# A change to a kernel

A Trainium2 kernel in Tile for eight cores. Each change is traced through the code before it is run; then its result is given, and at the end why.

## The inputs

From the reference program:

~~~python
kernel_name = 'mk_adaln_ffn_d2_seqx_r8_5d6784'
~~~

The reference program's inputs, by name, type and shape, before any split over the cores:

~~~text
x: bfloat16 [128, 32, 512]
cond_128: bfloat16 [128, 128]
fside_S_0: bfloat16 [32]
L0_cond_W0: bfloat16 [128, 128]
L0_cond_b0: bfloat16 [128]
L0_cond_W1: bfloat16 [128, 128]
L0_cond_b1: bfloat16 [128]
L0_cond_W2: bfloat16 [128, 8]
L0_cond_b2: bfloat16 [8]
L0_cond_weight: bfloat16 [8, 32, 32, 1]
L0_cond_bias_k: bfloat16 [8, 32]
L0_ffn_W_up: bfloat16 [512, 512]
L0_ffn_gate_w: bfloat16 [4, 512]
L0_ffn_expert_bias: bfloat16 [4]
L0_ffn_lora_A: bfloat16 [4, 8, 512]
L0_ffn_lora_B: bfloat16 [4, 512, 8]
L1_cond_weight: bfloat16 [32, 8, 9]
L1_cond_c_weight: bfloat16 [32, 128]
L1_ffn_W_base: bfloat16 [512, 512]
L1_ffn_b_base: bfloat16 [512]
L1_ffn_W_gate: bfloat16 [8, 512]
L1_ffn_A: bfloat16 [8, 16, 512]
L1_ffn_B: bfloat16 [8, 512, 16]
~~~

## The kernel

This version passes the check below.

~~~python
import ml_dtypes
import numpy as np
import concourse.libnrt as libnrt
from concourse import mybir
BF = mybir.dt.bfloat16
F32 = mybir.dt.float32
ALU = mybir.AluOpType
ACTF = mybir.ActivationFunctionType
AX = mybir.AxisListType
PE, DVE, ACT, POOL, SP = (
    mybir.EngineType.PE,
    mybir.EngineType.DVE,
    mybir.EngineType.Activation,
    mybir.EngineType.Pool,
    mybir.EngineType.SP,
)
BANKS = [0, 1, 2, 3, 4, 5, 6, 7, 2, 1, 3, 4, 5, 6, 7, 4, 3, 5, 6, 1, 7, 3, 4, 6, 5, 7, 1, 3, 2, 4, 6, 7, 3, 1, 2, 6, 4, 5, 7, 2, 1, 3, 4, 6, 5, 7, 1, 2, 3, 1, 2, 7, 4, 6, 3, 5, 1, 2, 1, 5, 2, 7, 4]
CONVS = (1, 2, 1)
CONV_OF = (0, 1, 1, 3)
CONV_LEN = (1, 2, 2, 1)
VIA_X = ()
VIA_O = ()
PIECES = [(0, 0, (0, 64)), (0, 0, (64, 128)), (0, 1, (0, 128)), (1, 0, (0, 128)), (1, 1, (0, 128)), (2, 0, (0, 128)), (2, 1, (0, 128)), (3, 0, (0, 128)), (3, 1, (0, 64)), (3, 1, (64, 128))]
ORDER = """
spin512 spin512 spin512 spin256 spin256 spin256 spin256 spin128 uT condT condTc uTc0:D rsW spin256 spin256
h1mm uTc1:A GU0 h1 W1f GU1 spin256 spin256 spin256 spin128 h2mm spin128 xT1 W2f h2 lgmm xTc1:A xT0 nm th
xTc0:D spin256 spin128 XWa1 den bkz wk4_0:A rec wk4_1:P XWa0 ex rs sT att XWb0 attlo wk4_2:P w36c:D wk4_3:D
attT sTc:A rs36 XG0 attTc XWc0:D xT2 rs36c:A XGc0:A aggmm0 rsWc xTc2:D lT aggmm1 agg0 lTc:A aggbmm GL XG1 agg1
ccwT XWb1 aggb ccwTc GS XGc1:A Z0 aggc2 XWc1:A xT3 aggc0 zs0 zmb Z1 xTc3:A zx0 XWa2 zm0 wd zs1 zT0 zx1 XG2
ctxmm M0 zTc0:D zm1 aggc3 ctxc D0 cwT XGc2:A aggc1 zT1 Z2 x1_0 XWb2 zs2 x1b0:P C0_0 zTc1:D XWc2:A zx2 C0_1 zm2
C0_2 C0_3 zT2 XG3 M1 y2_0_0:A y2_0_3:D y2_0_2:A D1 y2_0_1:D zTc2:A M2 XGc3:D y1_0_0 D2 x1_1 XWa3 Z3 y1_0_1
x1b1:P hg0_0 x1_2 hg0_1 XWb3 m8_0 zs3 C1_0 nb0 x1b2:P mk0 XWc3:A zx3 C1_1 zm3 u0 C1_2 rt0 zT3 C1_3 hw0 zTc3:A
hwT0 M3 y2_1_1:A y2_1_0:D D3 y2_1_2:A y2_1_3:D Ba0 hTc0:A y1_1_0 y2_2_3:A y2_2_0:A Bb0 x1_3 y2_2_1:A y2_2_2:A
OD0 y1_1_1 hg1_0 o0_0 hg1_1 C3_0 m8_1 mk1 Ba1 nb1 o0_1 u1 Bb1 rt1 hw1 y1_2_0 hwT1 C3_1 C3_2 hTc1:D hg2_0
y1_2_1 OD1 hg2_1 o1_0 C3_3 m8_2 nb2 mk2 o1_1 u2 rt2 hw2 Ba2 y2_3_0:A y2_3_1:D y2_3_2:A y2_3_3:D hwT2 Bb2
hTc2:A y1_3_0 OD2 y1_3_1 hg3_0 o2_0 spin256 hg3_1 Ba3 m8_3 mk3 Bb3 nb3 o2_1 u3 rt3 hw3 x1b3:D spin256 spin256
spin256 spin128 hwT3 hTc3:D spin256 spin256 spin128 OD3 o3_0 o3_1
"""
def input_shard_spec():
    batch = ("core_a", "core_b", "hbm")
    return {
        "x": (batch, None, None),
        "cond_128": (batch, None),
        "L0_ffn_W_up": (batch, None),
        "L0_ffn_lora_B": (None, batch, None),
        "L1_ffn_W_base": (batch, None),
        "L1_ffn_W_gate": (batch, None),
        "L1_ffn_A": (batch, None, None),
        "L1_ffn_B": (None, batch, None),
    }
def _constants():
    p = np.arange(128)
    ident = np.eye(128)
    gm = (p[:, None] % 32) // 8 == np.arange(4)[None, :]
    return np.concatenate([ident, gm], axis=1).astype(ml_dtypes.bfloat16)
def kernel(tc, ins, outs):
    nc = tc.nc
    out = outs[0]
    groups = [list(range(8))]
    def D(name):
        h = ins[name]
        return h[tuple(slice(None) for _ in h.shape)]
    table = nc.inline_tensor(_constants(), name="own_consts")
    with tc.sbuf_pool(name="w", bufs=1) as wp, tc.sbuf_pool(name="a", bufs=1) as ap, tc.psum_pool(
        name="ps", bufs=1
    ) as pp:
        osb = [wp.tile([128, 512], BF, name=f"osb{t}") for t in range(4)]
        recv = [wp.tile([128, 8, 256], BF, name=f"recv{n}") for n in range(len(PIECES))]
        cut = [(t, slice(*rows), slice(256 * c, 256 * c + 256)) for t, c, rows in PIECES]
        gathered = [wp.tile([128, 8, n], BF, name=f"gathered{k}") for k, n in enumerate((128, 128, 128, 328))]
        with tc.collective(
            replica_groups=groups, shared_outs=[r[:] for r in recv + gathered], sems=len(cut) + len(gathered)
        ) as cc:
            with tc.manual_schedule(engines={PE, ACT, DVE, POOL}):
                body(tc, nc, D, table, wp, ap, pp, osb, cc, gathered, cc.sems[len(cut) :])
            rows_of = out[:, :, :].rearrange("(r t i) c h -> t (i c) r h", r=8, t=4, i=4)
            for arm in tc.SwitchCoreId([POOL, SP], n=128):
                phys = int(arm)
                rank = arm.logical % 8
                root = libnrt.logical_to_physical_core_id(arm.logical - rank, 0)
                assert root // 8 == phys // 8
                if rank == 0:
                    total = 0
                    for r in range(1, 8):
                        src = libnrt.logical_to_physical_core_id(arm.logical + r, 0)
                        total += bin(libnrt.get_dma_mask_from_physical(src, phys)).count("1")
                    cc.wait_entry_barrier(synchronizes=[])
                    stored = set()
                    for n, (t, p, s) in enumerate(cut):
                        if t not in stored:
                            stored.add(t)
                            for c in (slice(0, 256), slice(256, 512)) if t == 0 else (slice(0, 512),):
                                nc.sync.dma_start(rows_of[t][:, 0, c], osb[t][:, c])
                        cc.wait_inc(cc.sems[n], total, acquire=[recv[n][p]])
                        nc.sync.dma_start(rows_of[t][p, 1:8, s], recv[n][p, 1:8, :])
                else:
                    mask = libnrt.get_dma_mask_from_physical(phys, root)
                    for n, (t, p, s) in enumerate(cut):
                        cc.remote_dma(
                            recv[n][p, rank, :],
                            osb[t][p, s],
                            remote_sem=cc.sems[n],
                            pid=root % 8,
                            routing_id=arm.pa.rid,
                            dma_engine_mask=mask,
                        )
def body(tc, nc, D, table, wp, ap, pp, osb, cc, gathered, gsems):
    te, ve, se, gp = nc.tensor, nc.vector, nc.scalar, nc.gpsimd
    def W(shape, dt, name):
        return wp.tile(shape, dt, name=name)
    banks = iter(BANKS)
    def bank(shape, dt=F32):
        n = next(banks)
        return pp.tile(shape, dt, name=f"bank{n}", offset=2048 * n)
    def tmp(shape, dt, name, bufs=2):
        return ap.tile(shape, dt, name=name, tag=name, bufs=bufs)
    cst = W([128, 132], BF, "cst")
    cond = W([128, 128], BF, "cond")
    W0, W1 = W([128, 128], BF, "W0"), W([128, 128], BF, "W1")
    W2 = W([128, 8], BF, "W2")
    b0, b1 = W([128, 1], BF, "b0"), W([128, 1], BF, "b1")
    b2 = W([128, 8], BF, "b2")
    wk = W([16, 32, 32], BF, "wk")
    bk = W([16, 32], BF, "bk")
    bkz = W([16, 640], BF, "bkz")
    x = [W([128, 2, 512], BF, f"x{h}") for h in range(2)]
    rows_u = W([128, 512], BF, "rows_u")
    rows_s = W([128, 512], BF, "rows_s")
    rows_l = W([128, 128], BF, "rows_l")
    eb = W([128, 36], BF, "eb")
    cw = W([128, 72], BF, "cw")
    ccw = W([128, 128], BF, "ccw")
    fs = W([128, 1], BF, "fs")
    bb = W([128, 512], BF, "bb")
    ones = W([128, 128], BF, "ones")
    ones = W([128, 128], BF, "ones")
    ve.memset(cond[:], 0.0)
    ve.memset(ones[:], 1.0)
    ve.memset(rows_u[64:128, :], 0.0)
    ve.memset(b2[:], 0.0)
    ve.memset(eb[:], 0.0)
    ve.memset(rows_l[:], 0.0)
    ve.memset(rows_s[64:128, :], 0.0)
    ve.memset(ccw[:], 0.0)
    ve.memset(bkz[:], 0.0)
    xv = D("x").rearrange("(t i) c h -> (i c) t h", t=4)
    wkv = D("L0_cond_weight").rearrange("k o i u -> k o (i u)").unsqueeze(0).to_broadcast([2, 8, 32, 32])
    sp = nc.sync
    sp.dma_start(cst[:], table[:, :])
    sp.dma_start(rows_u[0:64, :], D("L0_ffn_W_up"))
    sp.dma_start(cond[0:16, :], D("cond_128"))
    sp.dma_start(W0[:], D("L0_cond_W0"))
    sp.dma_start(W1[:], D("L0_cond_W1"))
    sp.dma_start(x[0][:], xv[:, 0:2, :])
    sp.dma_start(W2[:], D("L0_cond_W2"))
    sp.dma_start(wk[:], wkv)
    sp.dma_start(rows_s[81:113, :], D("L0_ffn_lora_A").rearrange("e r h -> (e r) h"))
    sp.dma_start(rows_s[113:117, :], D("L0_ffn_gate_w"))
    sp.dma_start(rows_s[0:64, :], D("L1_ffn_W_base"))
    sp.dma_start(rows_s[64:80, :], D("L1_ffn_A").rearrange("e r h -> (e r) h"))
    sp.dma_start(rows_s[80:81, :], D("L1_ffn_W_gate"))
    sp.dma_start(x[1][:], xv[:, 2:4, :])
    sp.dma_start(
        rows_l[0:64, 0:32].rearrange("p (e r) -> p e r", e=4), D("L0_ffn_lora_B").rearrange("e o r -> o e r")
    )
    sp.dma_start(rows_l[64:128, :].rearrange("p (e r) -> p e r", e=8), D("L1_ffn_B").rearrange("e o r -> o e r"))
    sp.dma_start(cw[:], D("L1_cond_weight").rearrange("o c k -> o (c k)").unsqueeze(0).to_broadcast([4, 32, 72]))
    sp.dma_start(ccw[0:32, :], D("L1_cond_c_weight"))
    sp.dma_start(bb[:], D("L1_ffn_b_base").unsqueeze(0).to_broadcast([128, 512]))
    gp.dma_start(b0[:], D("L0_cond_b0").unsqueeze(1))
    gp.dma_start(b1[:], D("L0_cond_b1").unsqueeze(1))
    gp.dma_start(b2[0:1, :], D("L0_cond_b2").unsqueeze(0))
    gp.dma_start(bk[:], D("L0_cond_bias_k").unsqueeze(0).to_broadcast([2, 8, 32]))
    gp.dma_start(eb[0:1, 32:36], D("L0_ffn_expert_bias").unsqueeze(0))
    gp.dma_start(fs[:], D("fside_S_0").unsqueeze(0).unsqueeze(2).to_broadcast([4, 32, 1]))
    ident = cst[:, 0:128]
    id16 = cst[0:16, 0:16]
    gm = cst[:, 128:132]
    half = W([128, 128], BF, "half")
    ve.memset(half[:], 0.5)
    h2 = W([128, 128], F32, "h2")
    ve.memset(h2[:], 0.0)
    att = W([128, 128], BF, "att")
    ve.memset(att[:], 0.0)
    attT = W([128, 16], BF, "attT")
    warm = W([1, 1], F32, "warm")
    se.activation(warm[:], ones[0:1, 0:1], ACTF.Gelu)
    agg32 = W([128, 4, 128], F32, "agg32")
    agg = W([128, 4, 128], BF, "agg")
    ve.memset(agg32[:], 0.0)
    x1p = []
    for n in CONVS:
        p = W([128, n, 640], BF, f"x1p{len(x1p)}")
        ve.memset(p[:, :, 0:4], 0.0)
        ve.memset(p[:, :, 516:520], 0.0)
        x1p += [(p[:, q, 4:516], p) for q in range(n)]
    wk4 = W([16, 32, 4, 32], BF, "wk4")
    W1f, W2f = W([128, 128], F32, "W1f"), W([128, 8], F32, "W2f")
    zm = [W([128, 128], BF, f"zm{t}") for t in range(4)]
    for t in range(4):
        ve.memset(zm[t][:], 0.0)
    xT = [W([128, 4, 128], BF, f"xT{t}") for t in range(4)]
    w36T = W([128, 4, 36], BF, "w36T")
    send_u = [W([128, 128], BF, f"send_u{h}") for h in range(2)]
    send_l, send_s = W([128, 128], BF, "send_l"), W([128, 328], BF, "send_s")
    all_u, all_l, all_s = gathered[0:2], gathered[2], gathered[3]
    ve.memset(send_s[:].rearrange("p (c o) -> p c o", c=4)[:, :, 81:82], 0.0)
    XW = [W([128, 512], BF, f"XW{t}") for t in range(4)]
    XG = [W([128, 36], F32, f"XG{t}") for t in range(4)]
    x1b = [W([128, 512], BF, f"x1b{t}") for t in range(4)]
    condT = W([128, 16], BF, "condT")
    h1 = W([128, 16], F32, "h1")
    nm, sm, rs = W([128, 1], F32, "nm"), W([128, 1], F32, "sm"), W([128, 1], F32, "rs")
    th, den, ex = W([128, 8], F32, "th0"), W([128, 8], F32, "den"), W([128, 8], F32, "ex")
    aggb = W([128, 4], F32, "aggb")
    rs36 = W([128, 36], F32, "rs36")
    rsw = W([128, 1], F32, "rsw")
    ccwT = W([128, 4, 32], BF, "ccwT")
    ctx = W([128, 16], F32, "ctx")
    wd = W([128, 9, 4, 8], BF, "wd")
    cwT = W([128, 9, 32], BF, "cwT")
    quarter = [slice(32 * i, 32 * i + 32) for i in range(4)]
    busy = bank([128, 512])
    P = {}
    steps = {}
    def step(*names):
        def add(f):
            for n in names:
                steps[n] = f
            return f
        return add
    def spin(cols):
        te.matmul(
            busy[:, 0:cols],
            ones[:],
            ones[:].unsqueeze(1).to_broadcast([128, cols // 128, 128]),
            start=True,
            stop=True,
        )
    def cp(eng, dst, src):
        (se.copy if eng == "A" else gp.tensor_copy if eng == "P" else ve.tensor_copy)(dst, src)
    @step("condT")
    def _():
        P["condT"] = bank([128, 16], BF)
        te.transpose(P["condT"][:], cond[:], cst[:, 0:16])
    @step("condTc")
    def _():
        ve.tensor_copy(condT[:], P["condT"][:])
    @step("h1mm")
    def _():
        P["h1"] = bank([128, 16])
        te.matmul(P["h1"][:], W0[:], condT[:], start=True, stop=True)
    @step("h1")
    def _():
        se.activation(h1[:], P["h1"][:], ACTF.Gelu, bias=b0[:])
    @step("W1f")
    def _():
        ve.tensor_copy(W1f[:], W1[:])
    @step("h2mm")
    def _():
        P["h2"] = bank([128, 16])
        te.matmul(P["h2"][:], W1f[:], h1[:], start=True, stop=True)
    @step("h2")
    def _():
        se.activation(h2[:, 0:16], P["h2"][:], ACTF.Gelu, bias=b1[:])
    @step("W2f")
    def _():
        se.mul(W2f[:], W2[:], 0.5)
    @step("lgmm")
    def _():
        P["lg"] = bank([128, 8])
        te.matmul(P["lg"][:], half[:], b2[:], start=True, stop=False)
        te.matmul(P["lg"][:], h2[:], W2f[:], start=False, stop=True)
    @step("nm")
    def _():
        ve.tensor_reduce(nm[:], P["lg"][:], op=ALU.max, axis=AX.X, negate=True)
    @step("th")
    def _():
        se.activation(th[:], P["lg"][:], ACTF.Tanh, bias=nm[:])
    @step("den")
    def _():
        ve.tensor_scalar(den[:], th[:], -1.0, 1.0, ALU.mult, ALU.add)
    @step("rec")
    def _():
        ve.reciprocal(den[:], den[:])
    @step("ex")
    def _():
        ve.scalar_tensor_tensor(ex[:], th[:], 1.0, den[:], ALU.add, ALU.mult, accum_out=sm[:])
    @step("rs")
    def _():
        ve.reciprocal(rs[:], sm[:])
    @step("att")
    def _():
        ve.tensor_scalar(att[:, 0:8], ex[:], rs[:], None, ALU.mult)
    @step("attlo")
    def _():
        ve.scalar_tensor_tensor(att[:, 8:16], ex[:], rs[:], att[:, 0:8], ALU.mult, ALU.subtract)
    @step("attT")
    def _():
        P["att"] = bank([128, 16], BF)
        te.transpose(P["att"][:], att[:], cst[:, 0:16])
    @step("attTc")
    def _():
        ve.tensor_copy(attT[:], P["att"][:])
    @step("wk4_0", "wk4_1", "wk4_2", "wk4_3")
    def _(n, e):
        o = slice(8 * int(n[-1]), 8 * int(n[-1]) + 8)
        cp(e, wk4[:, o], wk[:, o].unsqueeze(2).to_broadcast([16, 8, 4, 32]))
    @step("bkz")
    def _():
        gp.tensor_copy(
            bkz[:].rearrange("p (i q) -> p i q", q=160)[:, :, 0:32], bk[:].unsqueeze(1).to_broadcast([16, 4, 32])
        )
    @step("aggmm0", "aggmm1")
    def _(n):
        h = int(n[-1])
        P["pw", h] = bank([128, 16, 16])
        for o in range(16):
            te.matmul(
                P["pw", h][:, o, :], wk4[:, 16 * h + o].rearrange("p i c -> p (i c)"), attT[0:16, :], start=True, stop=True
            )
    @step("aggbmm")
    def _():
        P["pb"] = bank([128, 4])
        for i in range(4):
            te.matmul(
                P["pb"][:],
                bkz[:, 128 * i : 128 * i + 128],
                attT[0:16, :].rearrange("p (t i) -> p i t", i=4)[:, i],
                start=i == 0,
                stop=i == 3,
            )
    @step("agg0", "agg1")
    def _(n):
        h = int(n[-1])
        for i, g in enumerate(quarter):
            cp(
                "DA"[h],
                agg32[g, :, 32 * i + 16 * h : 32 * i + 16 * h + 16],
                P["pw", h][g].rearrange("p o (t i) -> p i t o", i=4)[:, i],
            )
    @step("aggb")
    def _():
        ve.tensor_copy(aggb[:], P["pb"][:])
    @step("aggc0", "aggc1", "aggc2", "aggc3")
    def _(n):
        t = int(n[-1])
        gp.tensor_copy(agg[:, t, :], agg32[:, t, :])
    @step("zmb")
    def _():
        for t in range(4):
            gp.tensor_copy(zm[t][:, 32:33], aggb[:, t : t + 1])
    @step("rs36")
    def _():
        P["pr"] = bank([128, 36])
        for hc in range(4):
            te.matmul(P["pr"][:], ones[:], w36T[:, hc, :], start=hc == 0, stop=hc == 3)
    @step("rs36c")
    def _(n, e):
        cp(e, rs36[:], P["pr"][:])
    @step("xT0", "xT1", "xT2", "xT3")
    def _(n):
        t = int(n[-1])
        P[n] = bank([128, 4, 128], BF)
        for hc in range(4):
            te.transpose(P[n][:, hc, :], x[t // 2][:, t % 2, hc * 128 : hc * 128 + 128], ident)
    @step("xTc0", "xTc1", "xTc2", "xTc3")
    def _(n, e):
        t = int(n[-1])
        cp(e, xT[t][:], P[f"xT{t}"][:])
    @step("uT")
    def _():
        P["u"] = bank([128, 4, 64], BF)
        for hc in range(4):
            te.transpose(P["u"][:, hc, :], rows_u[:, hc * 128 : hc * 128 + 128], cst[:, 0:64])
    @step("uTc0", "uTc1")
    def _(n, e):
        h = int(n[-1])
        cp(e, send_u[h][:].rearrange("p (c o) -> p c o", c=2), P["u"][:, 2 * h : 2 * h + 2, :])
    @step("w36c")
    def _(n, e):
        cp(e, w36T[:], P["s"][:, :, 81:117])
    def gather(k, dst, src):
        inc = cc.remote_dma_broadcast_einops(dst[:], src[:], remote_sem=gsems[k], repeat="R p f -> S p R f")
        cc.wait_inc(gsems[k], inc, acquire=[dst[:]])
    @step("GU0", "GU1")
    def _(n):
        h = int(n[-1])
        gather(h, all_u[h], send_u[h])
    @step("rsW")
    def _():
        ve.tensor_reduce(rsw[0:64, :], rows_u[0:64, :], op=ALU.add, axis=AX.X)
    @step("rsWc")
    def _():
        gp.tensor_copy(rows_l[0:64, 32:33], rsw[0:64, :])
    @step("lT")
    def _():
        P["l"] = bank([128, 128], BF)
        te.transpose(P["l"][:], rows_l[:], ident)
    @step("lTc")
    def _(n, e):
        cp(e, send_l[:], P["l"][:])
    @step("GL")
    def _():
        gather(2, all_l, send_l)
    @step("sT")
    def _():
        P["s"] = bank([128, 4, 128], BF)
        for hc in range(4):
            te.transpose(P["s"][:, hc, 0:117], rows_s[:, hc * 128 : hc * 128 + 128], cst[:, 0:117])
    @step("sTc")
    def _(n, e):
        cp(e, send_s[:].rearrange("p (c o) -> p c o", c=4)[:, :, 0:81], P["s"][:, :, 0:81])
    @step("GS")
    def _():
        gather(3, all_s, send_s)
    @step("ccwT")
    def _():
        P["ccw"] = bank([128, 32], BF)
        te.transpose(P["ccw"][:], ccw[:], cst[:, 0:32])
    @step("ccwTc")
    def _():
        ve.tensor_copy(ccwT[:], P["ccw"][:].unsqueeze(1).to_broadcast([128, 4, 32]))
    @step("wd")
    def _():
        gp.tensor_tensor(
            wd[:],
            cw[:].rearrange("p (c k) -> p k c", k=9).unsqueeze(2).to_broadcast([128, 9, 4, 8]),
            gm.unsqueeze(1).unsqueeze(3).to_broadcast([128, 9, 4, 8]),
            ALU.mult,
        )
    @step("cwT")
    def _():
        ve.transpose(cwT[:].rearrange("p a b -> p (a b)"), wd[:].rearrange("p a b c -> p (a b c)"))
    @step("ctxmm")
    def _():
        P["ctx"] = bank([128, 16])
        te.matmul(P["ctx"][:], ccwT[:].rearrange("p j o -> p (j o)"), condT[:], start=True, stop=True)
    @step("ctxc")
    def _():
        se.activation(ctx[:], P["ctx"][:], ACTF.Identity, bias=fs[:])
    T4 = range(4)
    @step(*[f"XG{t}" for t in T4])
    def _(n):
        t = int(n[-1])
        P[n] = bank([128, 36])
        for hc in range(4):
            te.matmul(P[n][:], xT[t][:, hc, :], w36T[:, hc, :], start=hc == 0, stop=hc == 3)
    @step(*[f"XGc{t}" for t in T4])
    def _(n, e):
        t = int(n[-1])
        cp(e, XG[t][:], P[f"XG{t}"][:])
    @step(*[f"XWa{t}" for t in T4], *[f"XWb{t}" for t in T4])
    def _(n):
        t, h = int(n[-1]), "ab".index(n[2])
        if h == 0:
            P["XW", t] = bank([128, 512])
        for q in range(2):
            te.matmul(
                P["XW", t][:],
                xT[t][:, 2 * h + q, :],
                all_u[h][:, :, 64 * q : 64 * q + 64],
                start=h + q == 0,
                stop=h + q == 2,
            )
    @step(*[f"XWc{t}" for t in T4])
    def _(n, e):
        t = int(n[-1])
        cp(e, XW[t][:], P["XW", t][:])
    @step(*[f"Z{t}" for t in T4])
    def _(n):
        t = int(n[-1])
        P[n] = bank([128, 36])
        te.matmul(P[n][:], ones[:], eb[:], start=True, stop=False)
        te.matmul(P[n][:], agg32[:, t, :], XG[t][:], start=False, stop=True)
    @step(*[f"zs{t}" for t in T4])
    def _(n):
        t = int(n[-1])
        P[n] = tmp([128, 36], F32, "zs")
        ve.scalar_tensor_tensor(P[n][:], rs36[:], aggb[:, t : t + 1], P[f"Z{t}"][:], ALU.mult, ALU.add)
    @step(*[f"zx{t}" for t in T4])
    def _(n):
        t = int(n[-1])
        P[n] = tmp([128, 1], F32, "m")
        ve.tensor_reduce(P[n][:], P[f"zs{t}"][:, 32:36], op=ALU.max, axis=AX.X)
    @step(*[f"zm{t}" for t in T4])
    def _(n):
        t = int(n[-1])
        zs = P[f"zs{t}"]
        ve.scalar_tensor_tensor(
            zm[t][:, 0:32].rearrange("p (e r) -> p e r", r=8),
            zs[:, 32:36].unsqueeze(2).to_broadcast([128, 4, 8]),
            P[f"zx{t}"][:],
            zs[:, 0:32].rearrange("p (e r) -> p e r", r=8),
            ALU.is_ge,
            ALU.mult,
        )
    @step(*[f"zT{t}" for t in T4])
    def _(n):
        t = int(n[-1])
        P[n] = bank([128, 128], BF)
        te.transpose(P[n][:], zm[t][:], ident)
    @step(*[f"zTc{t}" for t in T4])
    def _(n, e):
        t = int(n[-1])
        P[n] = tmp([128, 128], BF, "zT")
        cp(e, P[n][:], P[f"zT{t}"][:])
    @step(*[f"M{t}" for t in T4])
    def _(n):
        t = int(n[-1])
        P[n] = bank([128, 512])
        te.matmul(P[n][:], agg[:, t, :], XW[t][:], start=True, stop=False)
        if t in VIA_X:
            te.matmul(P[n][:], ident, x[t // 2][:, t % 2, :], start=False, stop=False)
    @step(*[f"D{t}" for t in T4])
    def _(n):
        t = int(n[-1])
        te.matmul(P[f"M{t}"][:], P[f"zTc{t}"][:], all_l[:, :, 0:64], start=False, stop=True)
    @step(*[f"x1_{t}" for t in T4])
    def _(n):
        t = int(n[-1])
        if t in VIA_X:
            se.copy(x1p[t][0], P[f"M{t}"][:])
        else:
            ve.tensor_tensor(x1p[t][0], P[f"M{t}"][:], x[t // 2][:, t % 2, :], ALU.add)
    @step(*[f"x1b{t}" for t in T4])
    def _(n, e):
        t = int(n[-1])
        (gp if e == "P" else ve).tensor_tensor(x1b[t][:], x1p[t][0], bb[:], ALU.add)
    @step(*[f"C{t}_{s}" for t in T4 for s in range(4)])
    def _(n):
        t, s = int(n[1]), int(n[3])
        c, xp = CONV_LEN[t], x1p[t][1]
        if s == 0:
            P["C", t] = [bank([128, c, 128]) for i in range(4)]
        for k in ((0, 1, 2), (3, 4), (5, 6), (7, 8))[s]:
            for i, g in enumerate(quarter):
                for j in range(4):
                    te.matmul(
                        P["C", t][i][32 * j : 32 * j + 32, :, :],
                        cwT[g, k, :],
                        xp[g, :, 32 * j + k : 32 * j + k + 512].rearrange("p n (b r) -> p n b r", r=128)[:, :, :, 0:32],
                        start=k == 0,
                        stop=k == 8,
                        tile_position=(32 * i, 32 * j),
                    )
    @step(*[f"y2_{t}_{i}" for t in T4 for i in range(4)])
    def _(n, e):
        t, i = int(n[3]), int(n[5])
        f = CONV_OF[t]
        if ("y2", t) not in P:
            P["y2", t] = tmp([128, 4, 4, 32], BF, "y2")
        dst = P["y2", t][:, :, i, :]
        src = P["C", f][i][:, t - f, :].rearrange("p (b r) -> p b r", r=32)
        bias = ctx[:, 4 * t + i : 4 * t + i + 1]
        if e == "A":
            se.activation(dst, src, ACTF.Identity, bias=bias)
        else:
            ve.tensor_scalar(dst, src, bias, None, ALU.add)
    @step(*[f"y1_{t}_{h}" for t in T4 for h in range(2)])
    def _(n):
        t, h = int(n[3]), int(n[5])
        if h == 0:
            P[f"y1_{t}"] = tmp([128, 4, 128], BF, "y1", 4)
        b = slice(2 * h, 2 * h + 2)
        ve.transpose(
            P[f"y1_{t}"][:, b].rearrange("p b q -> p (b q)"), P["y2", t][:, b].rearrange("p b i r -> p (b i r)")
        )
    @step(*[f"hg{t}_{h}" for t in T4 for h in range(2)])
    def _(n):
        t, h = int(n[2]), int(n[4])
        if h == 0:
            P[f"hg{t}"] = bank([128, 8, 17])
        for j in (2 * h, 2 * h + 1):
            te.matmul(
                P[f"hg{t}"][:],
                P[f"y1_{t}"][:, j, :],
                all_s[:, :, 82 * j + 64 : 82 * j + 81],
                start=j == 0,
                stop=j == 3,
            )
    @step(*[f"m8_{t}" for t in T4])
    def _(n):
        t = int(n[-1])
        P[n] = tmp([128, 8], F32, "m8")
        ve.max(P[n][:], P[f"hg{t}"][:, :, 16])
    @step(*[f"mk{t}" for t in T4])
    def _(n):
        t = int(n[-1])
        P[n] = tmp([128, 8], F32, "mk")
        ve.tensor_scalar(P[n][:], P[f"hg{t}"][:, :, 16], P[f"m8_{t}"][:, 1:2], 0.5, ALU.is_ge, ALU.mult)
    @step(*[f"nb{t}" for t in T4])
    def _(n):
        t = int(n[-1])
        P[n] = tmp([128, 1], F32, "nb")
        m8 = P[f"m8_{t}"]
        ve.tensor_scalar(P[n][:], m8[:, 0:1], m8[:, 1:2], -0.5, ALU.add, ALU.mult)
    @step(*[f"u{t}" for t in T4])
    def _(n):
        t = int(n[-1])
        P[n] = tmp([128, 8], F32, "u")
        se.activation(P[n][:], P[f"hg{t}"][:, :, 16], ACTF.Tanh, bias=P[f"nb{t}"][:])
    @step(*[f"rt{t}" for t in T4])
    def _(n):
        t = int(n[-1])
        P[n] = tmp([128, 8], F32, "rt")
        ve.scalar_tensor_tensor(P[n][:], P[f"u{t}"][:], 1.0, P[f"mk{t}"][:], ALU.add, ALU.mult)
    @step(*[f"hw{t}" for t in T4])
    def _(n):
        t = int(n[-1])
        P[n] = tmp([128, 8, 16], BF, "hw")
        ve.tensor_tensor(
            P[n][:],
            P[f"hg{t}"][:, :, 0:16],
            P[f"rt{t}"][:].unsqueeze(2).to_broadcast([128, 8, 16]),
            ALU.mult,
        )
    @step(*[f"hwT{t}" for t in T4])
    def _(n):
        t = int(n[-1])
        P[n] = bank([128, 128], BF)
        te.transpose(P[n][:], P[f"hw{t}"][:].rearrange("p e r -> p (e r)"), ident)
    @step(*[f"hTc{t}" for t in T4])
    def _(n, e):
        t = int(n[-1])
        P[n] = tmp([128, 128], BF, "hT")
        cp(e, P[n][:], P[f"hwT{t}"][:])
    @step(*[f"Ba{t}" for t in T4], *[f"Bb{t}" for t in T4])
    def _(n):
        t, h = int(n[-1]), "ab".index(n[1])
        if h == 0:
            P["B", t] = bank([128, 512])
        for j in (2 * h, 2 * h + 1):
            te.matmul(
                P["B", t][:], P[f"y1_{t}"][:, j, :], all_s[:, :, 82 * j : 82 * j + 64], start=j == 0, stop=False
            )
        if h and t in VIA_O:
            te.matmul(P["B", t][:], ident, x1b[t][:], start=False, stop=False)
    @step(*[f"OD{t}" for t in T4])
    def _(n):
        t = int(n[-1])
        te.matmul(P["B", t][:], P[f"hTc{t}"][:], all_l[:, :, 64:128], start=False, stop=True)
    @step(*[f"o{t}_{c}" for t in T4 for c in range(2)])
    def _(n):
        t, c = int(n[1]), int(n[3])
        s = slice(256 * c, 256 * c + 256)
        if t in VIA_O:
            se.copy(osb[t][:, s], P["B", t][:, s])
        else:
            ve.tensor_tensor(osb[t][:, s], P["B", t][:, s], x1b[t][:, s], ALU.add)
    for name in ORDER.split():
        name, _, eng = name.partition(":")
        if name.startswith("spin"):
            spin(int(name[4:]))
        else:
            f = steps[name]
            f(*(name, eng)[: f.__code__.co_argcount])
~~~

## The check

Each version is built for the chip and then run in the instruction-level simulator with its race detector on. The run must end, and the outputs must be finite and agree with the reference within bounds. A version can fail by a data race, a semaphore race, a deadlock, NaN or inf, wrong values, a read of memory that it has not written, or a refusal by the build. The simulator fills memory that was never written with NaN and refuses most reads of bytes that still belong to an earlier tile. Tile gives a tile its slot at its first write; tiles of one tag take their slots in the order in which the code first writes them, while other ready work may be reordered; a deadlock over slots is found when the kernel is built. The race detector takes semaphore waits and drains, with what follows from them, as order. Queue order serves between TensorE's matmuls and transposes, except in the row-tile case below; on another engine it does not order a compute instruction's write after an earlier compute instruction's read, whatever the distance. It also counts as data races, when nothing orders them, two engines on one PSUM bank and 32-partition quadrant, reads included; two matmuls from different row tiles of one tiling mode into one bank and quadrant; and two Pool instructions in which different Q7 cores both read or both write the same 16 partitions, the cores being counted from each operand's start partition. A wait on an engine's compute instruction covers its earlier compute instructions. Most reads of SBUF or PSUM bytes last written under another tensor's name are refused, padding included.

## Change 1, to the kernel above

~~~diff
--- before.py
+++ after.py
@@ -14,27 +14,29 @@
     mybir.EngineType.Pool,
     mybir.EngineType.SP,
 )
-BANKS = [0, 1, 2, 3, 4, 5, 6, 7, 2, 1, 3, 4, 5, 6, 7, 4, 3, 5, 6, 1, 7, 3, 4, 6, 5, 7, 1, 3, 2, 4, 6, 7, 3, 1, 2, 6, 4, 5, 7, 2, 1, 3, 4, 6, 5, 7, 1, 2, 3, 1, 2, 7, 4, 6, 3, 5, 1, 2, 1, 5, 2, 7, 4]
+BANKS = [0, 1, 2, 3, 4, 5, 6, 7, 2, 3, 1, 4, 5, 6, 7, 4, 2, 5, 1, 6, 7, 2, 4, 1, 2, 5, 4, 7, 6, 1, 5, 4, 3, 1, 7, 6, 5, 2, 4, 3, 1, 7, 6, 2, 5, 3, 7, 1, 1, 3, 5, 2, 7, 4, 1, 6, 3, 4, 2, 7, 5, 2, 4]
 CONVS = (1, 2, 1)
 CONV_OF = (0, 1, 1, 3)
 CONV_LEN = (1, 2, 2, 1)
 VIA_X = ()
-VIA_O = ()
+VIA_O = (3,)
+SPLIT_Z = (1, 2, 3)
 PIECES = [(0, 0, (0, 64)), (0, 0, (64, 128)), (0, 1, (0, 128)), (1, 0, (0, 128)), (1, 1, (0, 128)), (2, 0, (0, 128)), (2, 1, (0, 128)), (3, 0, (0, 128)), (3, 1, (0, 64)), (3, 1, (64, 128))]
 ORDER = """
-spin512 spin512 spin512 spin256 spin256 spin256 spin256 spin128 uT condT condTc uTc0:D rsW spin256 spin256
-h1mm uTc1:A GU0 h1 W1f GU1 spin256 spin256 spin256 spin128 h2mm spin128 xT1 W2f h2 lgmm xTc1:A xT0 nm th
-xTc0:D spin256 spin128 XWa1 den bkz wk4_0:A rec wk4_1:P XWa0 ex rs sT att XWb0 attlo wk4_2:P w36c:D wk4_3:D
-attT sTc:A rs36 XG0 attTc XWc0:D xT2 rs36c:A XGc0:A aggmm0 rsWc xTc2:D lT aggmm1 agg0 lTc:A aggbmm GL XG1 agg1
-ccwT XWb1 aggb ccwTc GS XGc1:A Z0 aggc2 XWc1:A xT3 aggc0 zs0 zmb Z1 xTc3:A zx0 XWa2 zm0 wd zs1 zT0 zx1 XG2
-ctxmm M0 zTc0:D zm1 aggc3 ctxc D0 cwT XGc2:A aggc1 zT1 Z2 x1_0 XWb2 zs2 x1b0:P C0_0 zTc1:D XWc2:A zx2 C0_1 zm2
-C0_2 C0_3 zT2 XG3 M1 y2_0_0:A y2_0_3:D y2_0_2:A D1 y2_0_1:D zTc2:A M2 XGc3:D y1_0_0 D2 x1_1 XWa3 Z3 y1_0_1
-x1b1:P hg0_0 x1_2 hg0_1 XWb3 m8_0 zs3 C1_0 nb0 x1b2:P mk0 XWc3:A zx3 C1_1 zm3 u0 C1_2 rt0 zT3 C1_3 hw0 zTc3:A
-hwT0 M3 y2_1_1:A y2_1_0:D D3 y2_1_2:A y2_1_3:D Ba0 hTc0:A y1_1_0 y2_2_3:A y2_2_0:A Bb0 x1_3 y2_2_1:A y2_2_2:A
-OD0 y1_1_1 hg1_0 o0_0 hg1_1 C3_0 m8_1 mk1 Ba1 nb1 o0_1 u1 Bb1 rt1 hw1 y1_2_0 hwT1 C3_1 C3_2 hTc1:D hg2_0
-y1_2_1 OD1 hg2_1 o1_0 C3_3 m8_2 nb2 mk2 o1_1 u2 rt2 hw2 Ba2 y2_3_0:A y2_3_1:D y2_3_2:A y2_3_3:D hwT2 Bb2
-hTc2:A y1_3_0 OD2 y1_3_1 hg3_0 o2_0 spin256 hg3_1 Ba3 m8_3 mk3 Bb3 nb3 o2_1 u3 rt3 hw3 x1b3:D spin256 spin256
-spin256 spin128 hwT3 hTc3:D spin256 spin256 spin128 OD3 o3_0 o3_1
+spin512 spin512 spin512 spin256 spin256 spin256 spin256 spin128 uT condT uTc0:A condTc rsW spin256 spin256
+h1mm GU0 h1 uTc1:D W1f GU1 spin256 spin256 spin256 spin128 h2mm spin128 xT0 W2f h2 lgmm xTc0:A xT1 nm th
+xTc1:D spin256 spin128 XWa0 den bkz wk4_0:A rec wk4_1:P XWa1 ex rs sT att XWb0 attlo w36c:A wk4_3:D wk4_2:A
+attT attTc spin256 spin128 xT2 XWc0:D rsWc aggmm0 xTc2:A aggbmm aggmm1 agg0 sTc:A wd lT ccwT agg1 XG0 aggb XG2
+lTc:D xT3 XGc0:A GL cwT rs36 Z0 aggc2 ccwTc rs36c:A xTc3:A aggc1 XG1 XWa2 zs0 aggc3 XGc2:D zmb XGc1:A XGl2 XG3
+zx0 XWb1 zm0 aggc0 XGl1 al2:P XGc3:D zT0 ctxmm XGl3 M0 GS zTc0:A Z2 XWc1:A al1:P D0 zs2 al3:P XWb2 ctxc x1_0
+Z1 Z3 XWc2:A zx2 zs1 x1b0:P C0_0 zs3 C0_1 zx1 zm2 C0_2 zm1 C0_3 zT2 zT1 y2_0_0:A y2_0_1:D XWa3 y2_0_2:A
+y2_0_3:D zTc1:A zTc2:D M2 y1_0_0 D2 zx3 hg0_0 y1_0_1 M1 x1_2 D1 hg0_1 Ba0 x1_1 x1b2:P m8_0 spin256 spin128
+C1_0 nb0 mk0 zm3 u0 x1b1:P C1_1 C1_2 rt0 hw0 C1_3 hwT0 Bb0 y2_1_2:A y2_1_1:D y2_1_3:A y2_1_0:D y2_2_2:A hTc0:D
+y1_1_0 y2_2_1:A spin256 spin128 OD0 y2_2_0:A zT3 XWb3 y1_1_1 y2_2_3:A o0_0 hg1_0 hg1_1 y1_2_0 XWc3:A Ba1 m8_1
+zTc3:D mk1 M3 nb1 o0_1 D3 u1 y1_2_1 hg2_0 rt1 spin256 spin128 hg2_1 hw1 m8_2 spin256 spin128 hwT1 x1_3 Bb1
+hTc1:A OD1 mk2 nb2 C3_0 u2 o1_0 C3_1 C3_2 rt2 hw2 o1_1 spin256 spin256 spin256 hwT2 C3_3 x1b3:D hTc2:A Ba2
+y2_3_3:A y2_3_2:D y2_3_1:A y2_3_0:D Bb2 y1_3_0 OD2 y1_3_1 hg3_0 o2_0 hg3_1 Ba3 m8_3 nb3 Bb3 mk3 o2_1 u3 rt3
+hw3 spin256 spin128 hwT3 hTc3:D spin256 spin256 spin128 OD3 o3_0 o3_1
 """
 def input_shard_spec():
     batch = ("core_a", "core_b", "hbm")
@@ -112,7 +114,7 @@
     def bank(shape, dt=F32):
         n = next(banks)
         return pp.tile(shape, dt, name=f"bank{n}", offset=2048 * n)
-    def tmp(shape, dt, name, bufs=2):
+    def tmp(shape, dt, name, bufs=4):
         return ap.tile(shape, dt, name=name, tag=name, bufs=bufs)
     cst = W([128, 132], BF, "cst")
     cond = W([128, 128], BF, "cond")
@@ -206,7 +208,9 @@
     all_u, all_l, all_s = gathered[0:2], gathered[2], gathered[3]
     ve.memset(send_s[:].rearrange("p (c o) -> p c o", c=4)[:, :, 81:82], 0.0)
     XW = [W([128, 512], BF, f"XW{t}") for t in range(4)]
-    XG = [W([128, 36], F32, f"XG{t}") for t in range(4)]
+    XG = [W([128, 36], BF if t in SPLIT_Z else F32, f"XG{t}") for t in range(4)]
+    XGl = [W([128, 36], BF, f"XGl{t}") for t in range(4)]
+    aggl = W([128, 4, 128], BF, "aggl")
     x1b = [W([128, 512], BF, f"x1b{t}") for t in range(4)]
     condT = W([128, 16], BF, "condT")
     h1 = W([128, 16], F32, "h1")
@@ -450,6 +454,14 @@
     def _(n, e):
         t = int(n[-1])
         cp(e, XG[t][:], P[f"XG{t}"][:])
+    @step(*[f"XGl{t}" for t in T4])
+    def _(n):
+        t = int(n[-1])
+        ve.tensor_tensor(XGl[t][:], P[f"XG{t}"][:], XG[t][:], ALU.subtract)
+    @step(*[f"al{t}" for t in T4])
+    def _(n, e):
+        t = int(n[-1])
+        (gp if e == "P" else ve).tensor_tensor(aggl[:, t, :], agg32[:, t, :], agg[:, t, :], ALU.subtract)
     @step(*[f"XWa{t}" for t in T4], *[f"XWb{t}" for t in T4])
     def _(n):
         t, h = int(n[-1]), "ab".index(n[2])
@@ -472,7 +484,12 @@
         t = int(n[-1])
         P[n] = bank([128, 36])
         te.matmul(P[n][:], ones[:], eb[:], start=True, stop=False)
-        te.matmul(P[n][:], agg32[:, t, :], XG[t][:], start=False, stop=True)
+        if t in SPLIT_Z:
+            te.matmul(P[n][:], agg[:, t, :], XG[t][:], start=False, stop=False)
+            te.matmul(P[n][:], agg[:, t, :], XGl[t][:], start=False, stop=False)
+            te.matmul(P[n][:], aggl[:, t, :], XG[t][:], start=False, stop=True)
+        else:
+            te.matmul(P[n][:], agg32[:, t, :], XG[t][:], start=False, stop=True)
     @step(*[f"zs{t}" for t in T4])
     def _(n):
         t = int(n[-1])
~~~

### Trace

1. The diff, hunk by hunk.
 - `BANKS` is a new list of 63 entries. `VIA_O` becomes `(3,)`, `SPLIT_Z = (1, 2, 3)` is new, and `ORDER` is rewritten.
 - `tmp` goes from 2 to 4 slots by default, for tags zs, m, zT, y2, m8, mk, nb, u, rt, hw and hT.
 - `XG[1..3]` become bf16. New buffers are `XGl` (four of [128,36] bf16) and `aggl` ([128,4,128] bf16).
 - New steps are `XGl{t}` (VectorE, reads the XG bank) and `al{t}` (Pool or VectorE, SBUF only).
 - `Z{t}` for t in 1..3 becomes four bf16 matmuls; Z0 is unchanged.
 - Semaphores and `PIECES` are untouched.

2. Does `BANKS` have enough entries for the new order? `busy` takes entry 0 (bank 0). The rest, in order:
 - uT1 condT2 h1mm3 h2mm4 xT0:5 lg6 xT1:7 XW0:2 XW1:3 sT1 attT4 xT2:5
 - aggmm0:6 aggb7 aggmm1:4 lT2 ccwT5 XG0:1 XG2:6 xT3:7 rs36:2 Z0:4 XG1:1
 - XW2:2 XG3:5 zT0:4 ctx7 M0:6 Z2:1 Z1:5 Z3:4 C0:3,1,7,6 zT2:5 zT1:2
 - XW3:4 M2:3 hg0:1 M1:7 Ba0:6 C1:2,5,3,7 hwT0:1 zT3:1 hg1:3 Ba1:5 M3:2
 - hg2:7 hwT1:4 C3:1,6,3,4 hwT2:2 Ba2:7 hg3:5 Ba3:2 hwT3:4

 That is 62 plus `busy`, exactly 63, so `next(banks)` never runs out.

3. Is any bank retaken while its older tile still has a reader further on? Banks 1 to 3, last reader against next writer:
 - Bank 1: uTc1 before sT. sTc (with w36c earlier) before XG0. XGc0 before XG1. XGc1 and XGl1 before Z2. zs2 before C0_0. y2_0_1 before hg0_0. hw0 before hwT0. hTc0 before zT3. zTc3 before C3_0.
 - Bank 2: condTc, XWa0; XWc0, lT; lTc, rs36; rs36c, XWa2; XWc2, zT1; zTc1, C1_0; y2_1_0 and y2_2_0, M3; x1_3, hwT2; hTc2, Ba3.
 - Bank 3: h1, XWa1; XWc1, C0_0; y2_0_0, M2; x1_2, C1_0; y2_1_2 and y2_2_2, hg1_0; hw1, C3_0.

 Every reader stands earlier in `ORDER`. XW1 stays open from XWa1 to XWb1, and no other tile uses bank 3 in that span.

4. Banks 4 to 7, the same test:
 - Bank 4: h2, attT; attTc, aggmm1; agg1, Z0; zs0, zT0; zTc0, Z3; zs3, XWa3; XWc3, hwT1; hTc1, C3_0; y2_3_3, hwT3.
 - Bank 5: xTc0, xT2; xTc2, ccwT; ccwTc, XG3; XGc3 and XGl3, Z1; zs1, zT2; zTc2, C1_0; y2_1_1 and y2_2_1, Ba1; o1_1, hg3_0.
 - Bank 6: th, aggmm0; agg0, XG2; XGc2 and XGl2, M0; x1_0, C0_0; y2_0_3, Ba0; o0_1, C3_0.
 - Bank 7: xTc1, aggbmm; aggb, xT3; xTc3, ctxmm; ctxc, C0_0; y2_0_2, M1; x1_1, C1_0; y2_2_3, hg2_0; hw2, Ba2.

 No tile waits on a reader that comes after its successor's first write, so no slot cycle arises here.

5. Do different row tiles meet in one bank and quadrant? Within each convolution i=0..3 uses four distinct banks, and j selects the quadrant through `P["C", t][i][32 * j : 32 * j + 32, :, :]`. Bank 3 goes from C0 i=0 to C1 i=2, and bank 7 from C0 i=2 to C1 i=3. M2 and M1 sit between, each after a y2 read that needed the earlier matmuls finished and before an x1 read that the next ones wait for. A chain of semaphore waits thus separates the row tiles.

6. The split Z steps: is each operand written before its read?
 - t=2: aggc2, XGc2:D, XGl2, al2:P, then Z2.
 - t=1: aggc1, XGc1:A, XGl1, al1:P, then Z1.
 - t=3: aggc3, XGc3:D, XGl3, al3:P, then Z3.
 - t=0 keeps `agg32` against the F32 `XG[0]`, with XGc0 and agg1 ahead of it. XGl0 and al0 are neither scheduled nor read.

 All bytes read were written under their own names.

7. Legality. `ve.tensor_tensor(XGl[t][:], P[f"XG{t}"][:], XG[t][:], ALU.subtract)` has one PSUM input; the Trainium skill's PSUM page allows VectorE at most one. XGc1:A and XGl1 read one bank from two engines, but XGl1 needs XGc1's output, so they are ordered. `al{t}:P` touches `agg32`, `agg` and `aggl` only, all SBUF, all starting at partition 0, so each Q7 core keeps its own partitions. No step marked P reads a PSUM tile.

8. Does the split lose too much? The sum hi·hi + hi·lo + lo·hi drops only lo·lo, and the lows are rounded again, leaving a relative error near 2^-16 per product, accumulated in fp32. The result feeds an `is_ge` choice of one expert of four, so a very near tie could flip. That is unlikely, and the wording of the bounds is not printed. The group has one `start=True` and one final `stop=True`, alone in its bank.

9. `VIA_O` for t=3. Bb3 adds `te.matmul(P["B", t][:], ident, x1b[t][:], start=False, stop=False)`; x1b3:D stands well before Bb3. The ident product reproduces the bf16 values, OD3 closes the group, and `se.copy` writes both halves of `osb[3]`. x1b is added once, since the `else` branch is skipped. The stores still read `osb[3]` through its tile.

10. Remaining producers in the new order.
 - M1 and M2: XWc1, XWc2, aggc1 and aggc2 precede; D1 and D2 follow zTc1 and zTc2.
 - C1_0 follows both x1_2 and x1_1, so its two-row tile is full; the pads were memset.
 - y1_1_0 follows all y2_1; y1_2_0 follows y2_2_3, the last of y2_2.
 - hg0_0 reads blocks 0 and 1, which y1_0_0 wrote; hg0_1 follows y1_0_1.
 - zmb precedes zT0; lT follows rsWc; C0_0 follows cwT, which follows wd.
 - GS now comes after M0, but after sTc and before hg0_0; every core sends in the same order, each send ahead of its wait.

11. Tags. With 4 slots and four tiles per tag, zs0, zs2, zs1, zs3 and zTc0, zTc1, zTc2, zTc3 never wait for a slot. SBUF growth is a few KiB (y2 2 KiB, aggl 1 KiB, the rest small) on a footprint well under 208 KiB; no sum is needed.

12. Weighing. No race, slot cycle or unwritten read was found. The riskiest new access is XGl3's read of bank 5 just before Z1 retakes it; its place ahead of `Z1` in `ORDER` closes it, as the tile's release waits for that read. The residual risk is numeric, a flipped expert choice. The forecast is that the version passes.

Verdict before the run: it passes the check (chance of passing: 88 in 100).

### Result

The version passed the check.

## Why change 1 passed

A near version deadlocked:

~~~text
concourse.bass_interp.DeadlockException: Deadlock detected!
Tile zs_566 (needed by I-567, InstTensorScalarPtr from kernel.py::497) is waiting for a slot of tag 'zs' (without tag= or offset=, a tile's tag is its name) of pool 'a' (bufs=2); all of that tag's slots are held by zs_491, zs_511.
If the tiles on a line above must be live at the same time, raise bufs= for their tag or give some of them another tag.
Core 0, ins I-601, InstTensorReduce from kernel.py::502 deadlocked waiting for instruction I-567, InstTensorScalarPtr from kernel.py::497 to start in instruction I-601
[cut]
~~~

From that version to this one:

~~~diff
--- before.py
+++ after.py
@@ -115,5 +115,5 @@
         n = next(banks)
         return pp.tile(shape, dt, name=f"bank{n}", offset=2048 * n)
-    def tmp(shape, dt, name, bufs=2):
+    def tmp(shape, dt, name, bufs=4):
         return ap.tile(shape, dt, name=name, tag=name, bufs=bufs)
     cst = W([128, 132], BF, "cst")
~~~

The change most easily breaks at tag `zs`. The new `ORDER` first writes zs0, zs2, zs1, zs3, but the last readers zm2 and zm1 stand behind zs3: `zx2 zs1 x1b0:P C0_0 zs3 C0_1 zx1 zm2`. When zs3 needs a slot, zs0 is already dead (zm0 has passed), while zs2 and zs1 are live. Three slots are therefore needed; `def tmp(shape, dt, name, bufs=4):` gives every zs tile its own.

The near version had `bufs=2`. Its message names zs_566 waiting, with both slots held by zs_491 and zs_511. Counting tiles and instructions in `ORDER` makes these zs3, zs2 and zs1, and I-601 is zx1. zs3 waits for zm2 or zm1 to release a slot. Both are VectorE steps behind it in the manual order, and zx1, which zm1 needs, waits for I-567 to start, so nothing can move.

The rule is in the message: tiles live at the same time need `bufs` to match. The old kernel was safe with 2 because its order put zm0 and zm1 before zs2, and zm2 before zs3. Three slots would suffice by this count (not run).

On a chip. No chip run of this version is shown, and a pass in the simulator leaves that open.

The trace in hindsight. The forecast rested on the right ground: step 11 decided it, with "With 4 slots and four tiles per tag", which removes every slot wait of the `tmp` tags, the one difference from the deadlocked run. Step 11 did not say that two slots would deadlock, and step 12 names "XGl3's read of bank 5" as riskiest, although the near version broke at zs; that reading order does hold.

Recounted, the bank list of step 2 (62 takes plus `busy`) and the reader pairs of steps 3 and 4 hold. 

Step 8's error size and step 11's unsummed space total were estimates. The pass settles both for this check: the split stayed within its bounds, and the build found room.

To carry over. When a reordered manual schedule changes how tiles of one tag overlap, count at each first write how many earlier tiles still have readers behind it in the manual order, on any engine, and compare that count plus one with the tag's `bufs`.
